# A change to a kernel

A Trainium2 kernel in raw Bass. Each change is traced through the code before it is run; then its result is given, and at the end why.

## The inputs

From the reference program:

~~~python
kernel_name = 'mk_sandwich_d1_jaxref_r8_ff4c01'
_drawn_inputs = setup_inputs
def setup_inputs(seed: int=0):
    np.random.seed(seed)
    _w = jnp.asarray
    def _L0_attn_setup():
        import jax, jax.numpy as jnp
        import numpy as np
        B, S, EMB = (2, 256, 512)
        NHEADS, KVHEADS, HEAD_D = (32, 8, 128)
        SPLITS = (NHEADS * HEAD_D, KVHEADS * HEAD_D, KVHEADS * HEAD_D)
        key = jax.random.key(seed)
        k1, k2, k3 = jax.random.split(key, 3)
        q = jax.random.normal(k1, (B, S, EMB), dtype=jnp.float32)
        w_qkv = jax.random.normal(k2, (sum(SPLITS), EMB), dtype=jnp.float32) * 0.02
        w_dense = jax.random.normal(k3, (EMB, NHEADS * HEAD_D), dtype=jnp.float32) * 0.02
        return {'q': q, 'w_qkv': w_qkv, 'w_dense': w_dense}
    _L0_attn_in = _L0_attn_setup()
    def _L0_ffn_setup():
        import jax, jax.numpy as jnp
        import numpy as np
        BS = 128
        FP8_MAX = 448.0
        def act_quant(x):
            T, K = x.shape
            xb = x.reshape(T, K // BS, BS)
            amax = jnp.max(jnp.abs(xb), axis=-1)
            scale = amax / FP8_MAX + 1e-12
            xq = (xb / scale[:, :, None]).reshape(T, K)
            return (xq, scale)
        def linear_dsv3(x, wq, w_scale):
            T, K = x.shape
            N = wq.shape[0]
            xq, xs = act_quant(x)
            xdq = (xq.reshape(T, K // BS, BS) * xs[:, :, None]).reshape(T, K)
            wdq = (wq.reshape(N // BS, BS, K // BS, BS) * w_scale[:, None, :, None]).reshape(N, K)
            return xdq @ wdq.T
        key = jax.random.key(seed)
        ks = jax.random.split(key, 4)
        DIM, INTER = (512, 1792)
        def make_qweight(k, n, m):
            w = jax.random.normal(k, (n, m), dtype=jnp.float32) * 0.02
            wb = w.reshape(n // BS, BS, m // BS, BS)
            amax = jnp.max(jnp.abs(wb), axis=(1, 3))
            scale = amax / FP8_MAX + 1e-12
            wq = (wb / scale[:, None, :, None]).reshape(n, m)
            return (wq, scale)
        x = jax.random.normal(ks[0], (2, 128, DIM), dtype=jnp.float32)
        w1, w1_scale = make_qweight(ks[1], INTER, DIM)
        w3, w3_scale = make_qweight(ks[2], INTER, DIM)
        w2, w2_scale = make_qweight(ks[3], DIM, INTER)
        return {'x': x, 'w1': w1, 'w1_scale': w1_scale, 'w3': w3, 'w3_scale': w3_scale, 'w2': w2, 'w2_scale': w2_scale}
    _L0_ffn_in = _L0_ffn_setup()
    _d = {'L0_attn_q': _L0_attn_in['q'], 'L0_attn_w_qkv': _L0_attn_in['w_qkv'], 'L0_attn_w_dense': _L0_attn_in['w_dense'], 'L0_ffn_w1': _L0_ffn_in['w1'], 'L0_ffn_w1_scale': _L0_ffn_in['w1_scale'], 'L0_ffn_w3': _L0_ffn_in['w3'], 'L0_ffn_w3_scale': _L0_ffn_in['w3_scale'], 'L0_ffn_w2': _L0_ffn_in['w2'], 'L0_ffn_w2_scale': _L0_ffn_in['w2_scale']}
    _x0 = _d['L0_attn_q']
    _d['L0_attn_q'] = jax.random.normal(jax.random.fold_in(jax.random.key(seed), 1), (1, 1024, 512), dtype=_x0.dtype)
    del _x0
    return _d
def setup_inputs(seed=0):
    import zlib
    import numpy as np
    out = dict(_drawn_inputs(seed))
    spreads = {}
    factors = {}
    for name, (base, spread) in spreads.items():
        noise = np.random.default_rng([zlib.crc32(name.encode()), seed]).standard_normal(out[name].shape)
        drawn = base * np.exp(spread * noise) if base else spread * noise
        out[name] = jnp.asarray(drawn.astype(out[name].dtype))
    for name, factor in factors.items():
        out[name] = (out[name] * factor).astype(out[name].dtype)
    return out
~~~

## The kernel

This version passes the check below. Parts that the changes do not touch are left out, as marked.

~~~python
from contextlib import ExitStack
import concourse.bass as bass
from concourse import mybir
F32 = mybir.dt.float32
F32R = mybir.dt.float32r
ALU = mybir.AluOpType
ACT = mybir.ActivationFunctionType
AXX = mybir.AxisListType.X
P = 128
BANK = 512
KB = 1024
NEG = -1.0e38
# ... lines 13 to 15 left out
def sandwich_kernel(nc, x, w_v, w_qk, w_dense, w_up, w_down, s_up, s_down, out):
    S, D = x.shape
    G, HG = w_dense.shape[0], w_dense.shape[2]
    KT = D // P
    NT = S // P
# ... lines 21 to 24 left out
    TPB = BANK // P
    T = G * NT
# ... lines 27 to 30 left out
    ORDER = [t for a in range(NT // 2) for t in (NT // 2 - 1 - a, NT - 1 - a)]
    LAST = ORDER[:NT - 2] + [ORDER[NT - 1], ORDER[NT - 2]]
    TILES = ORDER * (G - 1) + LAST
# ... lines 34 to 42 left out
    VALUES = ([(i, 0) for i in range(NT)] + [(i, 1) for i in range(NT // 2, NT)] + [(i, 1) for i in range(NT // 2)])
    def p_banks(t):
        return (TILES[t] + TPB) // TPB
# ... lines 46 to 52 stand in the diff
        s, g, items, following, two = t % NT, t // NT, [], t < T - 1, p_banks(t) == 2
        last = g == G - 1
        if t == 0:
            shares = [[], [], [], []]
        elif not two:
# ... lines 58 to 63 stand in the diff
            if following and not swapped(t + 1, h):
                items.append(("S", t + 1, h))
            if h >= 1:
                items += exps[:1]
# ... lines 68 to 71 left out
            if t == 1 and h == 0:
                items.append(("RQ", 3))
            if h == 2 and T - NT <= t < T - 2:
                items.append(("RQ", t + 2))
            if not last and s in (4, 5) and h % 2:
# ... lines 77 to 83 stand in the diff
                          ("P", t, 1, 2), ("PV", t, 0), ("P", t, 1, 3), ("PV", t, 1)]
            else:
                items += [("P", t, 1, 0), ("Y", t - 1, 3), ("P", t, 1, 1), ("P", t, 1, 2), ("PV", t, 0), ("PV", t, 1),
                          ("P", t, 1, 3)]
# ... lines 88 to 95 stand in the diff
            if not following:
                items.append(("X", 0))
        elif s in (4, 6):
            items.append(("D", g + 1, (s - 4) // 2))
        items += [("PV", t, j) for j in range(2 if two else 0, TILES[t] + 1)]
        items.append(("O", t))
        return items
# ... lines 103 to 123 stand in the diff
        ATTENTION += pair_items(t - 2)
    ATTENTION += [("PV", T - NT - 1, j) for j in range(TILES[T - NT - 1] + 1)] + [("O", T - NT - 1)]
    ATTENTION += [item for t in range(T - NT, T) for item in step_items(t)]
# ... lines 127 to 169 stand in the diff
    SOFT = {item: k for k, item in enumerate([(0, u) for u in range(HG)] + [item[1:] for item in ATTENTION if item[0] == "S"])}
    assert list(SOFT)[HG:] == [item[1:] for item in ATTENTION if item[0] == "E"]
    LAST_SCORE = [max(SOFT[t, u] for u in range(HG)) for t in range(T)]
    ACT_NORMS = {("P", 59, 1, 3): [("square_y", 0), ("norm_y", 0)], ("P", 60, 0, 0): [("square_x1", 0), ("square_y", 1)],
                 ("E", 61, 2): [("square_y", 2)], ("E", 62, 2): [("norm_y", 1)],
# ... lines 175 to 206 left out
    def keys_of(t, u):
        return (TILES[t] + 1) * P if swapped(t, u) else TILES[t] * P + SPAN * (u + 1)
    def swap_count(t, h):
        return SWAPPED.index(t) + 1
    def score_offset(n):
        return max(0, 2 * P - (n - BANK)) if n > BANK else 0
    with ExitStack() as ctx:
        base = -(-nc.sbuf_base // 64) * 64
        def at(name, kb, shape, dt=F32):
            return nc.alloc_sbuf_tensor_at(name, shape, dt, offset=base + int(kb * KB))
        def sem(name):
            return ctx.enter_context(nc.semaphore(name))
        PARTS = ("hi", "lo")
# ... lines 220 to 231 left out
        pT = [at(f"pT_{p}", 16 * n, [P, NT, BANK], F32R) for n, p in enumerate(PARTS)]
        pT_short = [at(f"pT_short_{p}", 162 + 8 * n, [P, TPB, BANK], F32R) for n, p in enumerate(PARTS)]
        wd = [[at(f"wd{e}_{p}", (182, 32)[e] + 8 * n, [P, HG, D], F32R) for n, p in enumerate(PARTS)] for e in range(2)]
        v = [[at(f"v{e}_{p}", (206, 48)[e] + 4 * n, [P, NT, P], F32R) for n, p in enumerate(PARTS)] for e in range(2)]
        probs_short = at("probs_short", 56, [P, HG, BANK])
# ... lines 237 to 245 stand in the diff
        y = at("y", 84, [P, NT, D])
        qT = [[at(f"qT{e}_{p}", 150 + 4 * e + 2 * n, [P, HG * P], F32R) for n, p in enumerate(PARTS)] for e in range(3)]
        q_raw = [at(f"q_raw{e}", 178 + 2 * e, [P, HG * P]) for e in range(2)]
        raw_wd = at("raw_wd", 134, [P, HG, D])
        xn1T = [at(f"xn1T_{p}", 100 + 16 * n, [P, KT, S], F32R) for n, p in enumerate(PARTS)]
# ... lines 251 to 266 left out
        mask = small("mask", [P, S])
# ... lines 268 to 279 left out
        g_sb = mask[:, 0:2 * CW].rearrange("p (s c) -> p s c", s=2)
        h_sb = mask[:, 2 * CW:4 * CW].rearrange("p (s c) -> p s c", s=2)
# ... lines 282 to 288 stand in the diff
        psO, psY = psOY[:, 0, :], psOY[:, 1, :]
        quad_bank = [psT[:, 0, :], psT[:, 1, :], psO, psY]
        x_in = [sem(f"x_in{i}") for i in range(NT)]
        scales_in = sem("scales_in")
        wv0_in = [sem(f"wv0_in{k}") for k in range(KT)]
        wv1_in = sem("wv1_in")
        raw_in = [sem(f"raw_in{e}") for e in range(2)]
        v_out = [sem(f"v_out{e}") for e in range(3)]
# ... lines 297 to 303 stand in the diff
        pool_passed, dve_passed, pool_step, ffn_step = (sem(n) for n in ("pool_passed", "dve_passed", "pool_step",
                                                                         "ffn_step"))
        wv_hi, wv_lo_pool, wv_lo_dve = sem("wv_hi"), sem("wv_lo_pool"), sem("wv_lo_dve")
        stat_x, rstd_x, offset_x, xn_ready = (sem(n) for n in ("stat_x", "rstd_x", "offset_x", "xn_ready"))
        x_full, x_hi, x_lo, x32_ready = (sem(n) for n in ("x_full", "x_hi", "x_lo", "x32_ready"))
        vu_full, vu_done = sem("vu_full"), sem("vu_done")
        tsum_ready, tf_hi, tf_lo = sem("tsum_ready"), sem("tf_hi"), sem("tf_lo")
        ssum_ready, wa_hi, wa_lo, ws_hi, ws_lo = (sem(n) for n in ("ssum_ready", "wa_hi", "wa_lo", "ws_hi", "ws_lo"))
        p_full, w_done, a_done = sem("p_full"), sem("w_done"), sem("a_done")
        q_hi, q_lo, kv_hi, kv_lo = (sem(n) for n in ("q_hi", "q_lo", "kv_hi", "kv_lo"))
        wd_ready = sem("wd_ready")
        stat_fin, rstd_fin = sem("stat_fin"), sem("rstd_fin")
        mean_y, var_y, rstd_y, off_y, yn_ready = (sem(n) for n in ("mean_y", "var_y", "rstd_y", "off_y", "yn_ready"))
        mean_x, x1_ready, var_x1, rstd_x1, off_x1, x1n_ready = (sem(n) for n in ("mean_x", "x1_ready", "var_x1", "rstd_x1",
                                                                                "off_x1", "x1n_ready"))
        own_step, xn1_ready = sem("own_step"), sem("xn1_ready")
        t_full, t_hi, t_done = sem("t_full"), sem("t_hi"), sem("t_done")
        s_full, s_done, e_done, r_done, p_ready = (sem(n) for n in ("s_full", "s_done", "e_done", "r_done", "p_ready"))
        o_full, o_hi, o_done, y_full, y_done = (sem(n) for n in ("o_full", "o_hi", "o_done", "y_full", "y_done"))
        scaled, up_ready, down_ready = sem("scaled"), sem("up_ready"), sem("down_ready")
        gu_full, g_done, h_made, h_step, h_scaled, h_ready = (sem(n) for n in ("gu_full", "g_done", "h_made", "h_step",
                                                                              "h_scaled", "h_ready"))
        ht_full, ht_hi, ht_done, d_full, d_done = (sem(n) for n in ("ht_full", "ht_hi", "ht_done", "d_full", "d_done"))
        z_ready, fin_ready, last_ready = sem("z_ready"), sem("fin_ready"), sem("last_ready")
# ... lines 328 to 330 left out
        def x_rows(t, i):
            first = 2 * B11 if i < NT // 2 else 2 * T4
# ... lines 333 to 337 left out
        def from_units(tile):
            return tile[:].rearrange("p (u b q) -> p b u q", u=HG, b=HG)
        def by_head(tile):
            return tile[:].rearrange("p (b u q) -> p b u q", u=HG, b=HG)
        def pT_of(t):
            return pT_short if t + 1 in SWAPPED else pT
        def turned(item):
            _, t, b, h = item
            return [u[:, b * TPB:min((b + 1) * TPB, TILES[t] + 1), h * P:(h + 1) * P] for u in pT_of(t)]
        def whole_row(t, u):
            if swapped(t, u):
                return probs_long[:, u, 0:keys_of(t, u)]
            buffer, n = (probs_mid, mid) if t == T - 2 else (probs_long, S) if TILES[t] >= TPB else (probs_short, BANK)
            return buffer[:, u, n - (TILES[t] + 1) * P:n]
        def column(t, u):
            return slice(SOFT[t, u] % (2 * HG), SOFT[t, u] % (2 * HG) + 1)
        def swap_number(t, u):
# ... lines 355 to 365 stand in the diff
        def _(sp):
            def load_x(i):
                sp.dma_start(xt[:, i, :], x[i * P:(i + 1) * P, :]).then_inc(x_in[i], 16)
            def load_kv(g):
                e = g % 2
                sp.dma_start(kT[e][1][:].bitcast(F32), k_scr[g]).then_inc(kv_in[e], 16)
# ... lines 372 to 394 stand in the diff
                if n >= 2:
                    sp.wait_ge(wa_lo, 3 * (n - 1))
# ... lines 397 to 442 left out
            sp.wait_ge(outA, 16 * QUADS)
            sp.wait_ge(outB, 16 * QUADS)
# ... lines 445 to 454 stand in the diff
                    if g >= 1:
                        sp.wait_ge(o_full, g * NT)
# ... lines 457 to 479 left out
        def _(pool):
# ... lines 481 to 484 left out
            def low(dst, source, hi):
                return nc.gpsimd.tensor_tensor(dst, source, hi.bitcast(F32), ALU.subtract)
            def values_weight(f, k):
                pool.wait_ge(wv_hi, f * KT + k + 1)
                cols = slice(f * BANK, (f + 1) * BANK)
                low(wv[1][:, k, cols], raw[f][:, k, :], wv[0][:, k, cols]).then_inc(wv_lo_pool, 1)
# ... lines 491 to 506 left out
            def weight_blocks(n):
                for k, (block_, f, e) in enumerate(((A11, 0, 0), (A12, 0, 1), (A22, 1, 1))):
                    pool.wait_ge(wa_hi, 3 * n + k + 1)
                    low(wf[n % 2][1][:, block_], raw[n % 2][:, 2 * e:2 * e + 2, f * 2 * P:(f + 1) * 2 * P],
                        wf[n % 2][0][:, block_]).then_inc(wa_lo, 1)
            def restore_kv(g, piece):
                pool.wait_ge(kv_hi, g * PIECES_KV + piece + 1)
                hi, lo = restored(g % 2, piece)
# ... lines 515 to 522 stand in the diff
                    if g >= 2:
                        pool.wait_ge(y_full, (g - 1) * NT)
                hi, lo = (t[:, h, :] for t in wd[g % 2])
                nc.gpsimd.tensor_scalar(hi, raw_wd[:, h, :], 1.0, 1.0, ALU.mult, ALU.mult).then_inc(pool_step, 1)
                pool.wait_ge(pool_step, g * HG + h + 1)
                low(lo, raw_wd[:, h, :], hi).then_inc(wd_ready, 1)
            def norm_head(t, h):
                pool.wait_ge(r_done, softmax_count(t, h))
                row = whole_row(t, h)[:, 0:keys_of(t, h)]
                nc.gpsimd.tensor_scalar(row, row, rsum[:, column(t, h)], 1.0, ALU.mult, ALU.mult).then_inc(p_ready, 1)
            def wait_apart():
                pool.sem_inc(pool_passed, 1)
            def prepare(c, slot, k):
# ... lines 536 to 544 left out
                nc.gpsimd.tensor_tensor(blocks, blocks, scales, ALU.mult).then_inc(ffn_step, 1)
                pool.wait_ge(ffn_step, step + 1)
                wait_apart()
                nc.gpsimd.tensor_scalar(hi, source, 1.0, 1.0, ALU.mult, ALU.mult).then_inc(ffn_step, 1)
                pool.wait_ge(ffn_step, step + 2)
                low(lo, source, hi).then_inc(done, 1)
# ... lines 551 to 554 left out
            def quantise_hidden(n, slot):
                pool.wait_ge(h_scaled, n + 1)
                wait_apart()
                for b in range(CB):
                    block_ = h_sb[:, slot, b * P:(b + 1) * P]
                    last = nc.gpsimd.tensor_scalar(block_, block_, hr[:, slot, b:b + 1], hs[:, slot, b:b + 1], ALU.mult,
                                                   ALU.mult)
                last.then_inc(h_ready, 1)
# ... lines 563 to 611 left out
            nc.gpsimd.memset(ident[:], 0.0).then_inc(const_ready, 1)
            pool.wait_ge(const_ready, 2)
            nc.gpsimd.affine_select(out=ident[:], in_=ident[:], compare_op=ALU.not_equal, fill=1.0, base=0,
                                    pattern=[[-1, P]], channel_multiplier=1).then_inc(const_ready, 1)
# ... lines 616 to 625 left out
            nc.gpsimd.memset(mask[:], 0.0).then_inc(const_ready, 1)
            pool.wait_ge(const_ready, 4)
            for b in range(HG):
                corner = mask[b * SPAN:(b + 1) * SPAN, S - SPAN:S]
                nc.gpsimd.affine_select(out=corner, in_=corner, compare_op=ALU.is_ge, fill=NEG, base=0,
                                        pattern=[[-1, SPAN]], channel_multiplier=1).then_inc(const_ready, 1)
            pool.wait_ge(const_ready, 4 + HG)
# ... lines 633 to 651 left out
            for u in range(HG - 1):
                nc.gpsimd.memset(probs_short[:, u, BANK - SPAN * (HG - 1 - u):BANK], 0.0).then_inc(const_ready, 1)
            for h in range(HG):
                norm_head(0, h)
# ... lines 656 to 662 stand in the diff
                elif kind == "RKV":
                    restore_kv(*args)
                elif kind == "RQ":
                    restore_q(*args)
                elif kind == "D":
                    for h in (0, 1):
                        split_dense(args[0], 2 * args[1] + h)
# ... lines 670 to 682 stand in the diff
                    norms(*norm)
            with pool.Fori(0, (C - 3) // 2) as r:
# ... lines 685 to 691 left out
        def _(act):
# ... lines 693 to 696 left out
            def values_weight(f, k):
# ... lines 698 to 701 left out
                nc.scalar.copy(wv[0][:, k, f * BANK:(f + 1) * BANK], raw[f][:, k, :]).then_inc(wv_hi, 1)
            def hi_of_x(i):
                act.wait_ge(x_full, i + 1)
                bank = psS[:, i % 4 // 2, i % 2 * BANK:(i % 2 + 1) * BANK]
                nc.scalar.copy(x_rows(xf[0], i), bank.rearrange("p (k c) -> p k c", c=P)).then_inc(x_hi, 1)
            def take_values(u):
# ... lines 708 to 710 left out
                nc.scalar.copy(vout[:, u % 3, :], quad_bank[u % 4]).then_inc(vu_done, 1)
            def hi_of_sum(k):
# ... lines 713 to 715 left out
                nc.scalar.copy(xf[0][:, 2 * (T1 + k):2 * (T1 + k) + 2, :], tsum[:, k]).then_inc(tf_hi, 1)
# ... lines 717 to 721 left out
            def weight_sums(n):
                for k in range(4):
                    act.wait_ge(ssum_ready, 4 * n + (1, 3, 2, 4)[k])
                    nc.scalar.copy(wf[n % 2][0][:, S1 + k], ssum[:, k]).then_inc(ws_hi, 1)
            def restore_kv(g, piece):
                if piece == 0:
                    act.wait_ge(kv_in[g % 2], 32 * (g // 2 + 1))
# ... lines 729 to 738 stand in the diff
                src = psT[:, TURN[item] % 2, 0:dst.shape[1] * P].rearrange("p (a b) -> p a b", b=P)
                nc.scalar.copy(dst, src).then_inc(t_hi, 1)
            def hi_of_swap(t, u):
                act.wait_ge(swap_turned, swap_number(t, u))
                act.wait_ge(o_full, t - 1)
                nc.scalar.copy(pT[0][:, 0:TILES[t] + 1, u * P:(u + 1) * P], squared(t, u)).then_inc(swap_hi, 1)
            def exponentials(t, h):
                act.wait_ge(s_done, softmax_count(t, h))
                row = whole_row(t, h)[:, 0:keys_of(t, h)]
# ... lines 748 to 750 left out
            def square(src, bias, var, done):
# ... lines 752 to 775 left out
            def silu_gate(n, slot):
                act.wait_ge(gu_full, n + 1)
                nc.scalar.activation(g_sb[:, slot, :], psS[:, slot, 0:CW], ACT.Silu).then_inc(g_done, 1)
            def hi_of_hidden(n, slot):
                act.wait_ge(ht_full, n + 1)
                nc.scalar.copy(hT[0][:, slot, :], psS[:, slot, BANK:BANK + CW]).then_inc(ht_hi, 1)
# ... lines 782 to 809 left out
            for q in range(QUADS):
# ... lines 811 to 816 left out
                nc.scalar.copy(p1[:], quad_bank[0]).then_inc(a_done, 1)
# ... lines 818 to 823 left out
                nc.scalar.copy(cA[:, 0:BANK], quad_bank[0]).then_inc(a_done, 1)
# ... lines 825 to 832 left out
                for piece in FIRST_KV.get(q, ()):
                    restore_kv(0, piece)
                if q in FIRST_Q:
# ... lines 836 to 842 stand in the diff
                elif kind == "H":
                    hi_of_swap(*args)
                elif kind == "E":
# ... lines 846 to 850 left out
                elif kind == "O":
                    act.wait_ge(o_full, args[0] + 1)
                    nc.scalar.copy(by_head(oT[0]), from_units(psO)).then_inc(o_hi, 1)
# ... lines 854 to 870 left out
        def _(dve):
            own = [0]
            def link(instruction):
                own[0] += 1
                instruction.then_inc(own_step, 1)
                dve.wait_ge(own_step, own[0])
# ... lines 877 to 891 left out
            def x_offset(i):
                dve.wait_ge(rstd_x, i + 1)
                nc.vector.tensor_scalar(nmean[:, i:i + 1], mv[:, i, 0:1], rstd[:, i:i + 1], -1.0, ALU.mult,
                                        ALU.mult).then_inc(offset_x, 1)
# ... lines 896 to 918 left out
            def masked_max(t, h):
                dve.wait_ge(s_full, softmax_count(t, h))
# ... lines 921 to 933 stand in the diff
            def inverse_sum(t, h):
                dve.wait_ge(e_done, softmax_count(t, h))
                nc.vector.reciprocal(rsum[:, column(t, h)], lsum[:, column(t, h)]).then_inc(r_done, 1)
            def lo_of_turn(item):
                hi, lo = turned(item)
                dve.wait_ge(t_hi, TURN[item] + 1)
# ... lines 940 to 949 stand in the diff
                hi, lo = [v_[:, 0:TILES[t] + 1, u * P:(u + 1) * P] for v_ in pT]
                lo_part(lo, squared(t, u), hi).then_inc(swap_lo, 1)
# ... lines 952 to 962 left out
            def norms(kind, n):
# ... lines 964 to 969 left out
                elif kind == "offset_y":
                    dve.wait_ge(rstd_y, n + 1)
                    nc.vector.tensor_scalar(yoff[:, col], ymean[:, col], rstd[:, col], None, ALU.mult).then_inc(off_y, 1)
                elif kind == "offset_x1":
                    i = LAST[n]
                    dve.wait_ge(rstd_x1, n + 1)
                    nc.vector.tensor_scalar(xoff[:, col], xmean[:, i:i + 1], rstd1[:, col], None,
                                            ALU.mult).then_inc(off_x1, 1)
# ... lines 978 to 988 left out
            def tile_scales(n):
                tile, slot = y[:, LAST[n], :], n % 2
# ... lines 991 to 994 left out
                for b in range(KT):
                    block_ = tile[:, b * P:(b + 1) * P]
                    last = nc.vector.tensor_scalar(block_, block_, qr[:, slot, b:b + 1], qs[:, slot, b:b + 1], ALU.mult,
                                                   ALU.mult)
                last.then_inc(xn1_ready, 1)
            def lo_of_xn1(i):
                hi, lo = (tile_of(t, LAST[i]) for t in xn1T)
# ... lines 1002 to 1041 left out
            for q in range(QUADS):
# ... lines 1043 to 1049 left out
                if q == QUADS - 1:
                    dve.wait_ge(const_ready, 4 + HG)
# ... lines 1052 to 1076 left out
                dve.wait_ge(p_full, 7 * q + 7)
                if q >= 1:
                    dve.wait_ge(outA, 16 * q)
# ... lines 1080 to 1086 stand in the diff
                elif kind == "T":
                    turn_squares(*args)
                elif kind == "H":
# ... lines 1090 to 1096 left out
                elif kind == "O":
                    dve.wait_ge(o_hi, args[0] + 1)
                    lo_part(by_head(oT[1]), from_units(psO), by_head(oT[0])).then_inc(o_done, 1)
# ... lines 1100 to 1140 left out
        def _(pe):
            def product(dst, pieces, start=True, stop=True, resumed=False):
                terms = [t for lhs, rhs in pieces for t in split_passes(lhs, rhs)]
                for k, (a, b) in enumerate(terms):
                    last = nc.tensor.matmul(dst, a, b, start=(start and k == 0), stop=(stop and k == len(terms) - 1),
                                            skip_group_check=resumed)
                return last
            def turn_tile(bank, src):
                for m in range(KT):
                    last = nc.tensor.transpose(bank[:, m * P:(m + 1) * P], src[:, m * P:(m + 1) * P], ident[:])
# ... lines 1151 to 1159 left out
            def values(u):
# ... lines 1161 to 1166 left out
                for k in range(KT):
# ... lines 1168 to 1171 left out
                    last = product(quad_bank[u % 4], [([x_rows(t, i)[:, k, :] for t in xf],
                                                       [t[:, k, f * BANK:(f + 1) * BANK] for t in wv])],
                                   start=(k == 0), stop=(k == KT - 1))
                last.then_inc(vu_full, 1)
            def quad(q, between):
# ... lines 1177 to 1180 left out
                for k, (name, bank, a, b) in enumerate(PRODUCTS):
# ... lines 1182 to 1200 left out
                            start=name not in ("P2", "P3"), resumed=name in ("P2", "P3")).then_inc(p_full, 1)
                    if k == 1:
                        for h in between:
# ... lines 1204 to 1210 stand in the diff
                if softmax_count(t, h) > 2:
                    pe.wait_ge(s_done, softmax_count(t, h) - 2)
                at_, key, slot = score_offset(n), 0, SOFT[t, h] % 2
# ... lines 1214 to 1222 stand in the diff
                    last = product(psS[:, slot, at_ + key:at_ + key + cols],
                                   [(queries, [u[:, key:key + cols] for u in kT[e]])])
                    key += cols
                last.then_inc(s_full, 1)
            def turn_probs(item):
                _, t, b, h = item
                turn = TURN[item]
                if turn >= 2:
                    pe.wait_ge(t_done, turn - 1)
# ... lines 1232 to 1238 left out
                for j in range(b * TPB, min((b + 1) * TPB, TILES[t] + 1)):
                    last = nc.tensor.transpose(bank[:, (j % TPB) * P:(j % TPB + 1) * P],
                                               whole_row(t, h)[:, j * P:(j + 1) * P], ident[:])
                last.then_inc(t_full, 1)
            def weighted_values(t, j):
                i = TILES[t]
                if j == 0:
                    if t == 0:
                        pe.wait_ge(w_done, 5 * QUADS - 3)
                    else:
                        pe.wait_ge(o_done, t)
# ... lines 1250 to 1256 stand in the diff
                    last = nc.tensor.matmul(psO, a, b, start=(j == 0 and k == 0), stop=(j == i and k == 2))
                if j == i:
                    last.then_inc(o_full, 1)
            def output_share(t, h):
# ... lines 1261 to 1269 left out
                for k, (a, b) in enumerate(terms):
                    last = nc.tensor.matmul(psY, a, b, start=(h == 0 and k == 0), stop=(h == HG - 1 and k == 2))
                if h == HG - 1:
                    last.then_inc(y_full, 1)
            def turn_xn1(i):
                if i >= 0:
                    pe.wait_ge(t_done, T_ATT + i - 1)
# ... lines 1277 to 1283 left out
            def turn_hidden(n, slot):
# ... lines 1285 to 1287 left out
                for m in range(CB):
                    last = nc.tensor.transpose(psS[:, slot, BANK + m * P:BANK + (m + 1) * P],
                                               h_sb[:, slot, m * P:(m + 1) * P], ident[:])
                last.then_inc(ht_full, 1)
# ... lines 1292 to 1298 left out
            pe.wait_ge(const_ready, 3)
# ... lines 1300 to 1306 left out
            for q in range(QUADS):
                if q == QUADS - 1:
# ... lines 1309 to 1315 stand in the diff
                elif kind == "P":
                    turn_probs(item)
                elif kind == "PV":
# ... lines 1319 to 1323 left out
                elif kind == "GU":
                    if args == [0]:
                        pe.wait_ge(up_ready, KT)
                        pe.wait_ge(s_done, T * HG)
                    pe.wait_ge(t_done, T_ATT + args[0] + 1)
                    gate_up(args[0], args[0] % 2, LAST[args[0]], up_w[0])
                elif kind == "DN":
                    if args == [0]:
                        pe.wait_ge(down_ready, CB)
                        pe.wait_ge(y_done, T)
# ... lines 1334 to 1350 left out
def kernel(L0_attn_q, L0_attn_w_qkv, L0_attn_w_dense, L0_ffn_w1, L0_ffn_w1_scale, L0_ffn_w3, L0_ffn_w3_scale,
# ... lines 1352 to 1356 left out
    S, D = x.shape
    KT, G, HG, C = D // P, 8, 4, 7
# ... lines 1359 to 1381 left out
    arrays, args = {}, []
    for name, a in (("x", x), ("w_v", w_v), ("w_qk", w_qk), ("w_dense", w_dense), ("w_up", w_up), ("w_down", w_down),
                    ("s_up", s_up), ("s_down", s_down)):
        arrays[f"in_{name}"] = np.ascontiguousarray(a)
        args.append(nc.dram_tensor(f"in_{name}", a.shape, F32, kind="ExternalInput").ap())
    args.append(nc.dram_tensor("result", (S, D), F32, kind="ExternalOutput").ap())
# ... lines 1388 to 1390 left out
~~~

## The check

Each version is built for the chip and then run in the instruction-level simulator with its race detector on. The run must end, and the outputs must be finite and agree with the reference within bounds. A version can fail by a data race, a semaphore race, a deadlock, NaN or inf, wrong values, a read of memory that it has not written, or a refusal by the build. The simulator fills memory that was never written with NaN and refuses most reads of bytes that still belong to an earlier tile. The race detector takes semaphore waits and drains, with what follows from them, as order. Queue order serves between TensorE's matmuls and transposes, except in the row-tile case below; on another engine it does not order a compute instruction's write after an earlier compute instruction's read, whatever the distance. It also counts as data races, when nothing orders them, two engines on one PSUM bank and 32-partition quadrant, reads included; two matmuls from different row tiles of one tiling mode into one bank and quadrant; and two Pool instructions in which different Q7 cores both read or both write the same 16 partitions, the cores being counted from each operand's start partition. A wait on an engine's compute instruction covers its earlier compute instructions. Most reads of SBUF or PSUM bytes last written under another tensor's name are refused, padding included.

## Change 1, to the kernel above

~~~diff
--- before.py
+++ after.py
@@ -46,7 +46,7 @@
     PIECES_KV = 4
     SPAN = P // HG
     SWAPPED = range(3, T - NT, 2)
-    SWAPS = (3, 2)
+    SWAPS = (3, 2, 1)
     def swapped(t, u):
         return t in SWAPPED and u in SWAPS
     def step_items(t):
@@ -58,6 +58,8 @@
             shares = [[], [0], [1], [2, 3]]
         else:
             shares = [[], [0], [1], []] if following else [[], [0, 1], [], [2]]
+        if t == T - NT:
+            items.append(("zeros",))
         exps = [("E", t + 1, h) for h in range(HG) if following and not swapped(t + 1, h)]
         for h in range(HG):
             items.append(("P", t, 0, h))
@@ -77,7 +79,8 @@
                 items.append(("RKV", g + 1, (s - 4) * 2 + h // 2))
         if t == 1:
             return items + [("P", t, 1, 0), *exps, ("Y", t - 1, 2), ("P", t, 1, 1), ("Y", t - 1, 3), ("P", t, 1, 2),
-                            ("P", t, 1, 3), ("A", t - 1), ("S", 3, 3), ("S", 3, 2)]
+                            ("P", t, 1, 3), ("A", t - 1),
+                            *[("S", 3, u) for u in SWAPS]]
         if two:
             if following:
                 items += [("P", t, 1, 0), *exps, ("Y", t - 1, 2), ("P", t, 1, 1), ("Y", t - 1, 3),
@@ -88,8 +91,6 @@
         items += exps if not two else []
         if t >= 1:
             items.append(("A", t - 1))
-        if t == T - NT:
-            items.append(("zeros",))
         if t == 0:
             items.append(("mask",))
         if last:
@@ -103,21 +104,25 @@
     def pair_items(t):
         g, s, last = t // NT, t % NT, TILES[t]
         turns = [("P", t + 1, 0, h) for h in range(HG)]
-        items = [("PV", t, 0), ("E", t + 2, 3), ("PV", t, 1), turns[0], ("PV", t, 2), ("E", t + 2, 2),
-                 turns[1], ("PV", t, 3), ("PV", t, 4)]
+        own = [h for h in range(HG) if not swapped(t + 2, h)]
+        items = [("PV", t, 0), *[("E", t + 2, u) for u in SWAPS[:1]], ("PV", t, 1), turns[0], ("PV", t, 2),
+                 *[("E", t + 2, u) for u in SWAPS[1:2]], turns[1], ("PV", t, 3), *[("E", t + 2, u) for u in SWAPS[2:3]],
+                 ("PV", t, 4), *[("E", t + 2, u) for u in SWAPS[3:]]]
         for j in range(5, last + 1):
             items += [*turns[j - 3:j - 2], ("PV", t, j)]
-        items += [("O", t), *turns[max(2, last - 2):], ("S", t + 2, 0), ("S", t + 2, 1), ("RQ", t + 3), ("Y", t, 0), ("Y", t, 1),
-                  ("E", t + 2, 0), ("Y", t, 2), ("E", t + 2, 1), ("Y", t, 3), ("T", t + 2, 3), ("A", t), ("T", t + 2, 2),
-                  ("RQ", t + 4), ("H", t + 2, 3)]
-        items += [("PV", t + 1, j) for j in range(TILES[t + 1] + 1)] + [("O", t + 1), ("H", t + 2, 2)]
+        items += [("O", t), *turns[max(2, last - 2):], *[("S", t + 2, u) for u in own], ("RQ", t + 3), ("Y", t, 0),
+                  ("Y", t, 1), *[("E", t + 2, u) for u in own[:1]], ("Y", t, 2), *[("E", t + 2, u) for u in own[1:]],
+                  ("Y", t, 3), ("A", t), *[("T", t + 2, u) for u in SWAPS], ("RQ", t + 4),
+                  *[("H", t + 2, u) for u in SWAPS[:2]]]
+        items += [("PV", t + 1, j) for j in range(TILES[t + 1] + 1)] + [("O", t + 1), *[("H", t + 2, u) for u in SWAPS[2:]]]
         items += [("S", t + 3, 0), ("S", t + 3, 1), ("E", t + 3, 0), ("S", t + 3, 2), ("E", t + 3, 1), ("S", t + 3, 3),
                   ("E", t + 3, 2)]
         if s in (3, 5):
             items += [("RKV", g + 1, s - 3), ("RKV", g + 1, s - 2), ("D", g + 1, (s - 3) // 2)]
-        far = [("S", t + 4, u) for u in SWAPS if swapped(t + 4, u)] + [None, None]
-        items += [("Y", t + 1, 0), far[0], ("E", t + 3, 3), ("P", t + 2, 0, 0), ("Y", t + 1, 1), far[1], ("P", t + 2, 0, 1),
-                  ("Y", t + 1, 2), ("P", t + 2, 1, 0), ("Y", t + 1, 3), ("P", t + 2, 1, 1), ("A", t + 1)]
+        far = [("S", t + 4, u) for u in SWAPS if swapped(t + 4, u)] + [None] * HG
+        last_turns = [("P", t + 2, b, h) for b in range(2) for h in own] + [None] * HG
+        items += [("Y", t + 1, 0), far[0], ("E", t + 3, 3), last_turns[0], ("Y", t + 1, 1), far[1], last_turns[1],
+                  ("Y", t + 1, 2), far[2], last_turns[2], ("Y", t + 1, 3), far[3], last_turns[3], ("A", t + 1)]
         return [item for item in items if item]
     ATTENTION = [item for t in range(2) for item in step_items(t)]
     for t in SWAPPED:
@@ -127,43 +132,6 @@
     ATTENTION += [("X", 1), ("GU", 0), *[("Y", T - 1, h) for h in range(HG)], ("A", T - 1), ("X", 2), ("GU", 1), ("TH", 0)]
     for n in range(2, NT):
         ATTENTION += [("X", n + 1)] * (n + 1 < NT) + [("GU", n), ("DN", n - 2), ("TH", n - 1)]
-    PE_MOVES = {("S", 0, 0): -12.1, ("S", 0, 2): -14.6, ("P", 1, 1, 0): -24.3, ("S", 1, 1): 13.7, ("Y", 1, 1): 8.1,
-                ("Y", 1, 2): 7, ("P", 2, 0, 0): 13.4, ("S", 2, 0): -6.5, ("S", 2, 2): -12.9, ("S", 2, 3): -37,
-                ("Y", 2, 0): 5.9, ("P", 3, 1, 0): 19.3, ("S", 3, 2): -13.1, ("S", 3, 3): -31.9, ("P", 4, 0, 0): -22,
-                ("S", 4, 1): -14.5, ("S", 4, 2): -10.2, ("S", 4, 3): -15.6, ("Y", 4, 0): 7.8, ("P", 5, 0, 1): 8.2,
-                ("P", 5, 1, 1): 11.3, ("P", 6, 0, 0): -8.7, ("P", 6, 0, 1): -20, ("P", 6, 0, 2): 6.1, ("S", 6, 0): -4.3,
-                ("S", 6, 2): -8.8, ("S", 6, 3): -19, ("P", 7, 0, 1): -14.1, ("S", 7, 2): -27.3, ("Y", 7, 3): 6.4}
-    ACT_MOVES = {("E",): 0.6, ("H",): 2.9, ("RQ",): -16.5, ("E", 0, 0): -4.8, ("E", 0, 2): 38.9, ("E", 0, 3): 9.9,
-                 ("RQ", 0): 3.2, ("E", 1, 1): -10.1, ("E", 1, 2): -22.3, ("H", 1, 2): 9.5, ("P", 1, 0, 0): -26.8,
-                 ("RKV", 1): -21.6, ("E", 2, 1): 16.5, ("E", 2, 2): -25.9, ("P", 2, 0, 2): 17.3, ("RKV", 2): -23.9,
-                 ("E", 3, 0): 10.2, ("E", 3, 2): -59.8, ("E", 3, 3): -3.8, ("P", 3, 1, 0): 20.4, ("E", 4, 3): 5.6,
-                 ("O", 4): 13.4, ("RQ", 4): 19.2, ("E", 5, 3): -30.6, ("H", 5, 3): 18, ("P", 5, 1, 1): 18.7,
-                 ("E", 6, 1): -17.1, ("H", 7, 2): 16.8, ("P", 7, 0, 0): 8.5, ("P", 7, 1, 0): 5.2, ("P", 7, 1, 1): -7.7}
-    DVE_MOVES = {("H",): 3, ("O",): -1.7, ("T",): 1.8, ("A", 0): 6.2, ("E", 0, 0): 19.1, ("E", 0, 1): 15.2,
-                 ("E", 0, 2): -19.5, ("S", 0, 0): -13.1, ("S", 0, 1): -3.9, ("S", 0, 2): -14.7, ("S", 0, 3): 14.3,
-                 ("E", 1, 1): -9.8, ("E", 1, 2): -26.3, ("E", 1, 3): -3.2, ("H", 1, 3): 7.6, ("P", 1, 0, 0): -23.4,
-                 ("P", 1, 1, 0): -11.6, ("P", 1, 1, 1): 9.4, ("S", 1, 2): -12.9, ("E", 2, 1): -15, ("E", 2, 2): -16.2,
-                 ("P", 2, 0, 2): 11.8, ("S", 2, 0): -14.1, ("S", 2, 2): -10.4, ("S", 2, 3): -33.1, ("E", 3, 3): -10.8,
-                 ("H", 3, 3): 13.9, ("O", 3): -3.8, ("P", 3, 0, 0): 7, ("S", 3, 3): -32, ("T", 3, 3): -1.1,
-                 ("E", 4, 3): 2.2, ("O", 4): 11.5, ("P", 4, 0, 1): -17.4, ("P", 4, 0, 2): -12.6, ("S", 4, 0): -5,
-                 ("S", 4, 1): -19.9, ("S", 4, 2): -17, ("E", 5, 2): -40.9, ("E", 5, 3): -4, ("H", 5, 3): 15.9,
-                 ("P", 5, 0, 1): 21.3, ("P", 5, 1, 0): -7.1, ("S", 5, 2): 1.1, ("S", 5, 3): -24, ("T", 5, 2): -7.9,
-                 ("T", 5, 3): 10.5, ("E", 6, 1): 10.9, ("P", 6, 0, 1): 2.3, ("S", 6, 0): -1.2, ("S", 6, 2): -26.7,
-                 ("S", 6, 3): -27.7, ("E", 7, 2): -44, ("H", 7, 2): 8.2, ("P", 7, 0, 0): -5.4, ("P", 7, 1, 0): -11.3,
-                 ("S", 7, 2): 4.1, ("T", 7, 2): 5.9}
-    POOL_MOVES = {("RQ",): -15.6, ("D", 0): 16.6, ("E", 0, 1): 50.4, ("E", 0, 2): -26.6, ("E", 1, 1): -23.3,
-                  ("RKV", 2): 22.1, ("RQ", 2): 37.9, ("E", 3, 0): -24.9, ("E", 3, 3): 20.4, ("RKV", 3): -14.2,
-                  ("RQ", 4): 24.4, ("E", 5, 3): -24.1, ("E", 7, 0): -19.7}
-    def in_order(moves):
-        first, end = ATTENTION.index(("PV", 1, 0)), ATTENTION.index(("O", T - NT - 1)) + 1
-        pairs = ATTENTION[first:end]
-        def place(k):
-            kind, *args = pairs[k]
-            name = (kind, args[1]) if kind in ("RKV", "D") else (kind, args[0] % NT, *args[1:])
-            return k + moves.get((kind,), 0) + moves.get(name, 0)
-        waiting = {kind: [item for item in reversed(pairs) if item[0] == kind] for kind, *_ in pairs}
-        return [*ATTENTION[:first], *(waiting[pairs[k][0]].pop() for k in sorted(range(len(pairs)), key=place)),
-                *ATTENTION[end:]]
     TURN = {item: k for k, item in enumerate(item for item in ATTENTION if item[0] == "P")}
     T_ATT = len(TURN)
     assert T_ATT % 2 == 0
@@ -237,9 +205,8 @@
         probs_long = at("probs_long", 100, [P, HG, S])
         mid = (TILES[T - 2] + 1) * P
         probs_mid = at("probs_mid", 116, [P, HG, mid])
-        back = [at(f"back{e}", 116 + 4 * e, [P, S]) for e in range(2)]
-        square = [at(f"square{e}", 124 + 4 * e, [P, S]) for e in range(2)]
-        mask_2 = at("mask_2", 68, [P, HG, 2 * P])
+        square = [at(f"square{u}", 116 + 4 * u, [P, S]) for u in range(HG)]
+        masks = [at(f"mask_{u}", (142, 64, 68)[u], [P, HG, 2 * P]) for u in range(HG - 1)]
         junk = [at(f"junk{e}", 64 + 2 * e, [P, D]) for e in range(2)]
         oT = [at(f"oT_{p}", 72 + 2 * n, [P, BANK], F32R) for n, p in enumerate(PARTS)]
         kT = [[at(f"kT{e}_{p}", (198, 76)[e] + 4 * n, [P, S], F32R) for n, p in enumerate(PARTS)] for e in range(2)]
@@ -282,7 +249,7 @@
         v_scr = nc.dram_tensor("v_scr", [G, P, NT, P], F32, kind="Internal").ap()
         k_scr = nc.dram_tensor("k_scr", [G, P, S], F32, kind="Internal").ap()
         q_scr = nc.dram_tensor("q_scr", [G * HG, P, S], F32, kind="Internal").ap()
-        p_scr = nc.dram_tensor("p_scr", [2, P, S], F32, kind="Internal").ap()
+        p_scr = nc.dram_tensor("p_scr", [HG, P, S], F32, kind="Internal").ap()
         psS = ctx.enter_context(nc.psum_tensor("psS", [P, 2, S], F32))
         psT = ctx.enter_context(nc.psum_tensor("psT", [P, 2, BANK], F32))
         psOY = ctx.enter_context(nc.psum_tensor("psOY", [P, 2, BANK], F32))
@@ -297,7 +264,7 @@
         outA, outB = sem("outA"), sem("outB")
         kv_in = [sem(f"kv_in{e}") for e in range(2)]
         q_in = [sem(f"q_in{e}") for e in range(2)]
-        swap_out, swap_in = [sem(f"swap_out{e}") for e in range(2)], [sem(f"swap_in{e}") for e in range(2)]
+        swap_out, swap_in = [sem(f"swap_out{u}") for u in range(HG)], [sem(f"swap_in{u}") for u in range(HG)]
         swap_turned, swap_hi, swap_lo = (sem(n) for n in ("swap_turned", "swap_hi", "swap_lo"))
         wd_in, ffn_in, out_done, ffn_free = sem("wd_in"), sem("ffn_in"), sem("out_done"), sem("ffn_free")
         const_ready = sem("const_ready")
@@ -355,11 +322,11 @@
             return len(SWAPS) * SWAPPED.index(t) + SWAPS.index(u) + 1
         def squared(t, u):
             m = TILES[t] + 1
-            return square[SWAPS.index(u)][:, 0:m * P].rearrange("p (k r) -> p k r", k=m)
+            return square[u][:, 0:m * P].rearrange("p (k r) -> p k r", k=m)
         def split_passes(a, b):
             (a_hi, a_lo), (b_hi, b_lo) = a, b
             return [(a_hi, b_hi), (a_hi, b_lo), (a_lo, b_hi)]
-        MASK_2 = 4 + HG + 2 * (HG - 1)
+        MASKS = 4 + HG + 2 * (HG - 1)
         FIRST_KV = {11: (0, 1), 12: (2, 3)}
         FIRST_Q = {13: 0, 14: 1}
         @block.sync
@@ -372,23 +339,18 @@
                 sp.dma_start(v[e][1][:].bitcast(F32), v_scr[g]).then_inc(kv_in[e], 16)
             def load_q(t):
                 g, i = t // NT, TILES[t]
-                for u in range(HG):
-                    lo = i * P + u * SPAN
-                    sp.dma_start(q_raw[t % 2][:, u * P:(u + 1) * P].rearrange("p (b q) -> p b q", b=HG),
-                                 q_scr[g * HG:(g + 1) * HG, :, lo:lo + SPAN].transpose([1, 0, 2])).then_inc(q_in[t % 2], 16)
+                sp.dma_start(q_raw[t % 2][:].rearrange("p (b q) -> p b q", b=HG),
+                             q_scr[g * HG:(g + 1) * HG, :, i * P:(i + 1) * P].transpose([1, 0, 2])).then_inc(q_in[t % 2], 16)
             def swap_away(t, u):
-                e = SWAPS.index(u)
                 sp.wait_ge(p_ready, softmax_count(t, u))
-                sp.dma_start(p_scr[e, :, 0:keys_of(t, u)], whole_row(t, u)).then_inc(swap_out[e], 16)
+                sp.dma_start(p_scr[u, :, 0:keys_of(t, u)], whole_row(t, u)).then_inc(swap_out[u], 16)
             def swap_back(t, u):
-                e, m = SWAPS.index(u), TILES[t] + 1
-                sp.wait_ge(swap_out[e], 16 * swap_count(t, u))
-                if swap_count(t, u) > 1:
-                    sp.wait_ge(swap_turned, swap_number(t - 2, u))
+                sp.wait_ge(swap_out[u], 16 * swap_count(t, u))
+                row, m = whole_row(t, u), TILES[t] + 1
                 for c in range(HG):
-                    sp.dma_start(back[e][c * SPAN:(c + 1) * SPAN, 0:m * P].rearrange("q (a x) -> q a x", a=HG),
-                                 p_scr[e, :, c * SPAN * m:(c + 1) * SPAN * m].rearrange("(a q) x -> q a x", a=HG)
-                                 ).then_inc(swap_in[e], 16)
+                    sp.dma_start(row[c * SPAN:(c + 1) * SPAN, :].rearrange("q (a x) -> q a x", a=HG),
+                                 p_scr[u, :, c * SPAN * m:(c + 1) * SPAN * m].rearrange("(a q) x -> q a x", a=HG)
+                                 ).then_inc(swap_in[u], 16)
             def load_dense(g):
                 sp.dma_start(raw_wd[:], w_dense[g]).then_inc(wd_in, 16)
             def load_half(n):
@@ -445,10 +407,11 @@
             for t in range(2, T):
                 g, n = divmod(t, NT)
                 if t - 3 in SWAPPED:
-                    for u in SWAPS:
+                    for k, u in enumerate(SWAPS):
                         swap_away(t - 3, u)
-                    for u in SWAPS:
-                        swap_back(t - 3, u)
+                        if k >= 1:
+                            swap_back(t - 3, SWAPS[k - 1])
+                    swap_back(t - 3, SWAPS[-1])
                 sp.wait_ge(q_lo, t - 1)
                 load_q(t)
                 if n == 4 and g + 1 < G:
@@ -515,8 +478,8 @@
                 low(lo, lo.bitcast(F32), hi).then_inc(kv_lo, 1)
             def restore_q(t):
                 pool.wait_ge(q_hi, t + 1)
-                hi, lo = (u[:] for u in qT[t % 3])
-                low(lo, q_raw[t % 2][:], hi).then_inc(q_lo, 1)
+                hi, lo = (from_units(u) for u in qT[t % 3])
+                low(lo, by_head(q_raw[t % 2]), hi).then_inc(q_lo, 1)
             def split_dense(g, h):
                 if h == 0:
                     pool.wait_ge(wd_in, 16 * g + 16)
@@ -656,7 +619,7 @@
             pool.wait_ge(p_full, 7 * QUADS)
             for u in range(HG - 1):
                 nc.gpsimd.memset(probs_long[:, u, S - SPAN * (HG - 1 - u):S], 0.0).then_inc(const_ready, 1)
-            for item in in_order(POOL_MOVES):
+            for item in ATTENTION:
                 kind, *args = item
                 if kind == "E":
                     norm_head(*args)
@@ -670,13 +633,17 @@
                 elif kind == "GU":
                     quantise_hidden(args[0], args[0] % 2)
                 elif kind == "mask":
-                    nc.gpsimd.memset(mask_2[:], 0.0).then_inc(const_ready, 1)
-                    pool.wait_ge(const_ready, MASK_2 + 1)
-                    nc.gpsimd.tensor_scalar(mask_2[:, 2, 2 * P - SPAN:2 * P], mask[:, S - SPAN:S], 1.0, 1.0, ALU.mult,
-                                            ALU.mult).then_inc(const_ready, 1)
-                    nc.gpsimd.memset(mask_2[:, 3, 2 * P - SPAN:2 * P], NEG).then_inc(const_ready, 1)
+                    for u in range(HG - 1):
+                        end = masks[u][:, :, 2 * P - SPAN:2 * P]
+                        nc.gpsimd.memset(masks[u][:], 0.0).then_inc(const_ready, 1)
+                        pool.wait_ge(const_ready, MASKS + 3 * u + 1)
+                        nc.gpsimd.memset(end[:, u + 1:HG, :], NEG).then_inc(const_ready, 1)
+                        nc.gpsimd.tensor_scalar(end[:, u, :], mask[:, S - SPAN:S], 1.0, 1.0, ALU.mult,
+                                                ALU.mult).then_inc(const_ready, 1)
                 elif kind == "zeros":
                     pool.wait_ge(swap_lo, len(SWAPS) * len(SWAPPED))
+                    for u in SWAPS[1:]:
+                        nc.gpsimd.memset(probs_long[:, u, S - SPAN * (HG - 1 - u):S], 0.0).then_inc(const_ready, 1)
                     for u in range(HG - 1):
                         nc.gpsimd.memset(probs_mid[:, u, mid - SPAN * (HG - 1 - u):mid], 0.0).then_inc(const_ready, 1)
                 for norm in POOL_NORMS.get(item, ()):
@@ -729,10 +696,10 @@
                 hi, lo = restored(g % 2, piece)
                 nc.scalar.copy(hi, lo.bitcast(F32)).then_inc(kv_hi, 1)
             def restore_q(t):
-                act.wait_ge(q_in[t % 2], 16 * HG * (t // 2 + 1))
+                act.wait_ge(q_in[t % 2], 16 * (t // 2 + 1))
                 if t >= 3:
                     act.wait_ge(s_full, LAST_SCORE[t - 3] + 1)
-                nc.scalar.copy(qT[t % 3][0][:], q_raw[t % 2][:]).then_inc(q_hi, 1)
+                nc.scalar.copy(from_units(qT[t % 3][0]), by_head(q_raw[t % 2])).then_inc(q_hi, 1)
             def hi_of_turn(item):
                 dst = turned(item)[0]
                 act.wait_ge(t_full, TURN[item] + 1)
@@ -836,7 +803,7 @@
                     restore_q(FIRST_Q[q])
             exponentials(0, 2)
             exponentials(0, 3)
-            for item in in_order(ACT_MOVES):
+            for item in ATTENTION:
                 kind, *args = item
                 if kind == "P":
                     hi_of_turn(item)
@@ -921,13 +888,11 @@
                 n, first, keys = keys_of(t, h), score_offset(keys_of(t, h)), mask[:, S - keys_of(t, h):S]
                 if swapped(t, h):
                     first = BANK - n // 2
-                if h in SWAPS and t - 2 in SWAPPED and p_banks(t) == 2:
-                    dve.wait_ge(swap_out[SWAPS.index(h)], 16 * swap_count(t - 2, h))
                 out, scores = whole_row(t, h)[:, 0:n], psS[:, SOFT[t, h] % 2, first:first + n]
-                if swapped(t, h) and h == 2:
-                    dve.wait_ge(const_ready, MASK_2 + 3)
+                if swapped(t, h) and h < HG - 1:
+                    dve.wait_ge(const_ready, MASKS + 3 * (HG - 1))
                     out, scores = (u.rearrange("p (c x) -> p c x", c=HG) for u in (out, scores))
-                    keys = mask_2[:, :, 2 * P - n // HG:2 * P]
+                    keys = masks[h][:, :, 2 * P - n // HG:2 * P]
                 nc.vector.tensor_tensor_reduce(out=out, in0=scores, in1=keys, scale=-SCALE, scalar=-NEG,
                                                op0=ALU.add, op1=ALU.min,
                                                accum_out=negmax[:, column(t, h)]).then_inc(s_done, 1)
@@ -940,10 +905,10 @@
                 src = psT[:, TURN[item] % 2, 0:lo.shape[1] * P].rearrange("p (a b) -> p a b", b=P)
                 lo_part(lo, src, hi).then_inc(t_done, 1)
             def turn_squares(t, u):
-                e, m = SWAPS.index(u), TILES[t] + 1
-                dve.wait_ge(swap_in[e], 16 * HG * swap_count(t, u))
-                nc.vector.transpose(square[e][:, 0:m * P].rearrange("p (k a q) -> p a k q", k=m, a=HG),
-                                    back[e][:, 0:m * P].rearrange("p (a k x) -> p a k x", a=HG, k=m)
+                m = TILES[t] + 1
+                dve.wait_ge(swap_in[u], 16 * HG * swap_count(t, u))
+                nc.vector.transpose(square[u][:, 0:m * P].rearrange("p (k a q) -> p a k q", k=m, a=HG),
+                                    whole_row(t, u).rearrange("p (a k x) -> p a k x", a=HG, k=m)
                                     ).then_inc(swap_turned, 1)
             def lo_of_swap(t, u):
                 dve.wait_ge(swap_hi, swap_number(t, u))
@@ -1080,7 +1045,7 @@
                 nc.vector.tensor_tensor(cA[:, BANK:S], quad_bank[3], u2[:], ALU.add).then_inc(w_done, 1)
             inverse_sum(0, 2)
             inverse_sum(0, 3)
-            for item in in_order(DVE_MOVES):
+            for item in ATTENTION:
                 kind, *args = item
                 if kind == "P":
                     lo_of_turn(item)
@@ -1204,7 +1169,7 @@
                             scores(0, h)
             def scores(t, h):
                 n, e = keys_of(t, h), t // NT % 2
-                if h in (0, SWAPS[0]):
+                if h == (SWAPS[0] if t in SWAPPED else 0) or t in SWAPPED and h == 0:
                     pe.wait_ge(q_lo, t + 1)
                     if t % NT <= 1:
                         pe.wait_ge(kv_lo, (t // NT) * PIECES_KV + 2)
@@ -1214,9 +1179,10 @@
                 queries = [u[:, h * P:(h + 1) * P] for u in qT[t % 3]]
                 if swapped(t, h):
                     for c, lo in ((0, BANK - n // 2), (2, BANK)):
-                        dst = psS[:, slot, lo:lo + n // 2].rearrange("p (c k x) -> p c k x", c=2, x=SPAN)
-                        last = product(dst, [(queries, [u[:, 0:n].rearrange("p (k c x) -> p c k x", c=HG, x=SPAN)[:, c:c + 2]
-                                                        for u in kT[e]])])
+                        m = TILES[t] if c == 2 and h < 2 else TILES[t] + 1
+                        dst = psS[:, slot, lo:lo + n // 2].rearrange("p (c k x) -> p c k x", c=2, x=SPAN)[:, :, 0:m]
+                        last = product(dst, [(queries, [u[:, 0:n].rearrange("p (k c x) -> p c k x", c=HG,
+                                                                            x=SPAN)[:, c:c + 2, 0:m] for u in kT[e]])])
                     key = n
                 while key < n:
                     cols = max(2 * P, min(BANK - (at_ + key) % BANK, n - key))
@@ -1250,7 +1216,9 @@
                     if t % NT == 0:
                         pe.wait_ge(kv_lo, (t // NT + 1) * PIECES_KV)
                 if j % TPB == 0:
-                    pe.wait_ge(t_done, TURN["P", t, j // TPB, 1 if t in SWAPPED else HG - 1] + 1)
+                    turned_here = [h for h in range(HG) if not swapped(t, h)]
+                    if turned_here:
+                        pe.wait_ge(t_done, TURN["P", t, j // TPB, turned_here[-1]] + 1)
                 if t in SWAPPED and j == 0:
                     pe.wait_ge(swap_lo, swap_number(t, SWAPS[-1]))
                 for k, (a, b) in enumerate(split_passes([u[:, j, :] for u in v[t // NT % 2]], [u[:, j, :] for u in pT_of(t)])):
@@ -1309,7 +1277,7 @@
                     scores(0, 0)
                     scores(0, 1)
                 quad(q, (2, 3) if q == QUADS - 1 else ())
-            for item in in_order(PE_MOVES):
+            for item in ATTENTION:
                 kind, *args = item
                 if kind == "S":
                     scores(*args)
~~~

### Trace

1. Hunks, in order.
- `SWAPS` becomes (3, 2, 1). ("zeros",) moves to the head of step 56. The t == 1 tail emits S(3,3), S(3,2), S(3,1).
- `pair_items` is rewritten around `own` = [0]; swapped steps keep 2 P items.
- The MOVES tables and `in_order` go; the engines walk `ATTENTION`.
- `back` goes. `square[u]` takes 116+4u KB for four units. `masks` sit at 142, 64 and 68 KB. `p_scr` has 4 rows, `swap_out`/`swap_in` have 4 semaphores each.
- `load_q` is one DMA, and restore_q does the unit permutation.
- `swap_back` lands in `whole_row`, and SP interleaves away and back. The pool mask and zeros code changes.
- `masked_max` loses its swap_out wait. `turn_squares` reads `whole_row`.
- PE: new q_lo condition, shorter score matmuls for c == 2 with h < 2, and a new t_done wait.

2. Item order. ORDER is 3,7,2,6,1,5,0,4, so swapped t = 3,5,7,9 have tiles 6,5,4,7, and even steps before step 62 have tiles at most 3. S order from pair_items(1) is (3,3),(3,2),(3,1),(3,0),(4,0..3),(5,3),(5,2),(5,1). E order is (3,3),(3,2),(3,1),(3,0),(4,0..3), then (5,3) in the next pair. The `assert list(SOFT)[HG:] ==` holds. P items per pair fall from 8 to 6, over 27 pairs, a drop of 54, so T_ATT stays even.

3. Space. probs_long is 100 to 116, squares 116 to 132, raw_wd 134 to 142, masks 142 to 146, 64 to 68 and 68 to 72, oT from 72, qT from 150. Does masks[1] meet `junk` (64 to 68)? The printed square norms start at ("P",59,1,3), while the last mask reader is S(55,u), whose s_done precedes E(55,u) on ACT. That is ordered. Tensors of lines 251 to 266 and 220 to 231 are left out, so an overlap at 142 cannot be seen. Early-phase readers are behind the mask memset: by then pool has waited on r_done of step 1, which rests on q loads after `outA`, `outB`.

4. const_ready. MASKS = 4+4+6 = 14. u = 0: memset gives 15, wait 15, then 17. u = 1: 18, wait 18, then 20. u = 2: 21, wait 21, then 23. DVE waits 14+9 = 23. The NEG block and the triangle are disjoint columns, and both follow the zero memset through the wait. Contents: c < u zero, c = u triangle, c > u NEG, which is the causal rule for unit u in (c k x) order.

5. Score matmul, h = 1, t = 3, n = 896. c = 0 writes columns 64 to 512; c = 2 begins at 512 with m = 6 of 7, leaving 704 to 736 and 928 to 960 of the slot unwritten in this call. DVE reads all 896. Is that a read of never-written PSUM? The early `hi_of_x` bank read covers all four psS banks over i = 0..7, each filled by 4 transposes of 128 columns in `turn_tile`. So finite values are there, under the same name. The Trainium skill's PSUM page says `first_mm` clears bits and leaves data readable. Old value plus -1e38 times -SCALE is about 9e36, which loses the min, and its exp is 0. Order of the old write is covered by s_full. h = 2 keeps all m tiles, as chunk 2 is partly visible.

6. Query load. Source is [d, b, q] of 128 queries, destination (b q). ACT copies `by_head(q_raw)` to `from_units(qT)`, both p b u q, giving (u b q). Pool subtracts under the same views. One DMA gives 16 per load: t = 0 waits 16, t = 2 waits 32, t = 4 waits 48. load_q(t) waits `q_lo` t-1, so the buffer of t-2 is free. Three free dims match the O item's DVE use.

7. In-place swap. swap_back waits `swap_out[u]` for 16*count, so the outgoing read of the row has landed. Row partition c*32+q gets (a, k, x); the transpose gives square[c*32+x, k, a, q], and key k*128+c*32+x meets column (a q) of unit u. Each swap adds 64 to `swap_in[u]`, and the wait is 64*count: 64, 128, up to 27*64. `p_scr[u]` is overwritten by swap_away(5,u) only after p_ready(5,u), which follows S(5,u), which follows T(3,u) on its swap_in wait.

8. Removed swap_out wait. DVE transposes row (3,u) and later writes it in masked_max(5,u); queue order does not order that. Does a wait intervene? T(3,u) increments swap_turned; ACT's hi_of_swap waits for it and increments swap_hi; DVE's lo_of_swap waits `swap_hi`. All three H items, including H(3,1) after O(2), precede S(5,3). The same holds for 55 and S(57,h). Row 0 is read by PE transposes, and DVE lo_of_turn has passed t_hi before S(5,0).

9. square[u] reuse. T(5,u) overwrites what lo_of_swap(3,u) read. PE's PV(3,0) waits `swap_lo` at swap_number(3,1) = 3, then o_full, then ACT's o_hi, then DVE's O(3), all before T(5,u). ACT's read is behind swap_hi. pT hi waits o_full >= t-1, so PV(t-2) has finished; the even step before each swapped one uses pT_short.

10. Progress. T(3,u) needs SP's swaps, which need E(3,1) from pool, early in pair_items(1). SP reaches t = 6 after load_q(5), which needs RQ(3), in step 1. ACT's RQ(5) needs load_q(5), also before the swap. H(3,1) sits after O(2), whose PVs need turns of step 2 and O(1). PV(3,0) needs H(3,1), one pair earlier. S(9,3) in pair_items(5) follows RQ(9) and RKV(1,0..3). PV's wait uses TURN[P,t,b,0], which exists for b = 0 and 1. No cycle appears.

11. Column reuse. rsum has 8 columns. E(5,3) reuses (3,3)'s, whose pool read precedes p_ready, the DMA and T(3,3) on DVE. E(5,0) reuses (3,0)'s, after P(3,1,0). E(4,0) reuses (2,0)'s, after P(2,0,0).

12. Zeros. Swapped-back data dirties the tails of rows 1 and 2 at t = 9, 17 and so on (1024 keys). The memsets clear row 2 from 992 and row 1 from 960; row 3 has no tail and row 0 is never swapped. Pool waits swap_lo for 3*27 = 81, reached at H(55,1), before step 56. The move places the memsets before norm_head(57,h), so a p_ready wait covers them for PE. S(57,1) writes only columns below 960. probs_mid (116 to 126) overlaps squares, whose last readers are inside the 81.

13. Weighing. The riskiest access is the stale psS read of unit 1; the full-bank transposes of the early phase and the NEG mask close it. Next is the row reuse on DVE, closed by `dve.wait_ge(swap_hi, swap_number(t, u))`. What remains open is only unprinted allocation around 142 KB. The forecast is a pass.

Verdict before the run: it passes the check (chance of passing: 79 in 100).

### Result

The version passed the check.

## Why change 1 passed

A near version failed with a data race:

~~~text
RaceCondition: Single-core race (core 0)
READ(probs_long_82) without proper synchronization with prior op WRITE(probs_long_82) which is Pool instruction #511, but this READ is only synchronized with Pool instructions through #507.
Prior Instruction I-2106 :  PL Memset wait:S[swap_lo]>=81 out=[dt.float32@probs_long_82_set+928:[[4096, 128], [1, 96]]] mode=Const constant=0  update:S[const_ready]++1
[cut]
~~~

From that version to this one:

~~~diff
--- before.py
+++ after.py
@@ -59,4 +59,6 @@
         else:
             shares = [[], [0], [1], []] if following else [[], [0, 1], [], [2]]
+        if t == T - NT:
+            items.append(("zeros",))
         exps = [("E", t + 1, h) for h in range(HG) if following and not swapped(t + 1, h)]
         for h in range(HG):
@@ -90,6 +92,4 @@
         if t >= 1:
             items.append(("A", t - 1))
-        if t == T - NT:
-            items.append(("zeros",))
         if t == 0:
             items.append(("mask",))
@@ -643,5 +643,5 @@
                 elif kind == "zeros":
                     pool.wait_ge(swap_lo, len(SWAPS) * len(SWAPPED))
-                    for u in range(HG - 1):
+                    for u in SWAPS[1:]:
                         nc.gpsimd.memset(probs_long[:, u, S - SPAN * (HG - 1 - u):S], 0.0).then_inc(const_ready, 1)
                     for u in range(HG - 1):
~~~

Swapping back into `whole_row` fills the tails of rows 2 and 1 of `probs_long` with rearranged probabilities whenever a swapped tile has 1024 keys (t = 9, 17 and so on). Step 57 (tile 7) transposes full rows, so those tails must be zero again. The earlier kernel swapped into `back`, so its "zeros" item cleared only `probs_mid`.

In the near version the item stood after all four E(57,h). PE's wait on p_ready reaches only the norms, which Pool issues before the memsets. The message shows this: the memset waits swap_lo >= 81 and writes 96 columns at +928, which is row 0 (1024 - 96), while the read is ordered with Pool only through #507, not #511. The reader is not named; it is likely the PE transpose of row 0 for step 57.

This version puts ("zeros",) before the first E(57,h). By the race detector's rule, a wait on an engine's compute instruction covers its earlier compute instructions, so p_ready now covers the memsets. `for u in SWAPS[1:]` drops row 0, which is never swapped. An early row-0 memset would probably race the transposes of (55,0), which read columns 384 to 1023 and come after H(55,1), so swap_lo does not cover them (not run).

On a chip. No chip run of this version is shown, and a pass in the simulator leaves that open.

The trace in hindsight. The forecast was right. Step 12 decided it: tails dirtied at t = 9, 17, rows cleared from 992 and 960, and memsets before norm_head(57,h). Step 13 ranks other places as riskier. Step 12 gives "row 0 is never swapped" but does not test a row-0 memset.

Step 2, "S order from pair_items(1) is (3,3),(3,2),(3,1)": these three come from step_items(1); pair_items(1) starts at (3,0).

Step 3, "rests on q loads after `outA`, `outB`": the loop after those waits is `range(2, T)`; queries 0 and 1 belong to `FIRST_Q`, at quads 13 and 14, so that reason holds through query 2, whose ("RQ", 2) stands before E(1,2) in step 0.

Step 3 also leaves 142 KB open, and step 5's 9e36 rests on an unprinted SCALE. The pass settles the overlap doubt in the simulator only.

To carry over. When a change reuses a buffer whose padding must stay zero, list which rows are dirtied, and check that the clearing stands before the increment the reader waits on and after a wait that covers earlier readers.
